# A change to a kernel

A Trainium2 kernel in raw Bass. Each change is traced through the code before it is run; then its result is given, and at the end why.

## The inputs

The reference program's inputs, by name, type and shape:

~~~text
x: float32 [4, 256, 256]
ctx_512: float32 [4, 256, 64]
L0_attn_Wq: float32 [256, 256]
L0_attn_Wk: float32 [256, 256]
L0_attn_Wv: float32 [256, 256]
L0_attn_Wo: float32 [256, 256]
L0_attn_rms_w: float32 [256]
L0_xattn_W_k: float32 [64, 64]
L0_xattn_b_k: float32 [64]
L0_xattn_ln_gamma: float32 [256]
L0_xattn_ln_beta: float32 [256]
L0_ffn_Wr: float32 [256, 8]
L0_ffn_We: float32 [8, 256, 256]
L0_ffn_be: float32 [8, 256]
~~~

## The kernel

This version passes the check below. Parts that the changes do not touch are left out, as marked.

~~~python
from contextlib import ExitStack
import numpy as np
import concourse.bass as bass
from concourse import mybir
F32 = mybir.dt.float32
F32R = mybir.dt.float32r
U32 = mybir.dt.uint32
ALU = mybir.AluOpType
ACT = mybir.ActivationFunctionType
AX_X = mybir.AxisListType.X
P = 128
B, T, D = 4, 256, 256
TILES = T // P
KC = D // P
# ... lines 15 to 20 stand in the diff
UNITS = TILES * E // 2
LN_EPS, RMS_EPS, SIM_EPS = 1e-5, 1e-5, 1e-6
SIM_SCALE = T ** -0.5
FRONT_STEPS, BACK_STEPS = 2, 14
C_IDENT = 0
C_COS = C_IDENT + P
C_SIN = C_COS + TILES * ROT
# ... lines 28 to 34 stand in the diff
    f = np.float32
    start = 2.0 ** (-2.0 ** (-(np.log2(H) - 3)))
    slopes = np.array([start * start ** i for i in range(H)], f)
    r = np.exp(-slopes.astype(np.float64))
    pos = np.arange(P)
    c = np.zeros((P, C_ALL), f)
    c[:, C_IDENT:C_IDENT + P] = np.eye(P, dtype=f)
    freq = (f(1.0 / 1024.0) ** np.linspace(0.0, 1.0, ROT, dtype=f)).astype(f)
    theta = (np.arange(T, dtype=f)[:, None] * freq[None, :]).astype(f).astype(np.float64)
    cos = np.cos(theta).reshape(TILES, P, ROT).transpose(1, 0, 2)
    sin = np.sin(theta).reshape(TILES, P, ROT).transpose(1, 0, 2)
    c[:, C_COS:C_SIN] = cos.reshape(P, -1)
    c[:, C_SIN:C_KDEC] = np.stack([sin, -sin], axis=2).reshape(P, -1)
    c[:, C_KDEC:C_QDEC] = r[None, :] ** (P - 1.0 - pos[:, None])
# ... lines 49 to 65 stand in the diff
    def begin(self, i):
        self.i, self.n = i, 0
    def tick(self):
        self.n += 1
        return 1
    def now(self):
        return self.i * self.each + self.n
def decoder_layer(nc, x, ctx, wq, wk, wv, wo, rms_w, w_k, b_k, ln_gamma, ln_beta, wr, we, be,
                  consts, decay, out):
    with ExitStack() as stack:
        def sb(name, shape, dt=F32):
            return stack.enter_context(nc.sbuf_tensor(name, shape, dt))
# ... lines 78 to 84 stand in the diff
        rms_col = sb("rms_col", [P, KC])
        w_ctx = sb("w_ctx", [DC, DC])
        w_ctxT = sb("w_ctxT", [DC, DC])
        b_ctx = sb("b_ctx", [DC, 1])
        gam = sb("gam", [P, T])
        bet = sb("bet", [P, T])
        w_r = sb("w_r", [P, KC, E])
        w_r_s = [sb(f"w_r_{n}", [P, KC, E], F32R) for n in ("hi", "lo")]
        w_e = sb("w_e", [P, KC, E * D])
        w_e_s = [sb(f"w_e_{n}", [P, KC, E * D], F32R) for n in ("hi", "lo")]
        b_e = sb("b_e", [E, D])
        nhalf = sb("nhalf", [P, 2])
        onescol = sb("onescol", [P, 1])
        ident = cst[:, C_IDENT:C_IDENT + P]
        xin = sb("xin", [P, TILES, D])
        xres = sb("xres", [P, TILES, D])
        cin = sb("cin", [P, TILES, DC])
        ctxT = sb("ctxT", [DC, T])
        kvT = sb("kvT", [DC, T])
        kv = sb("kv", [P, TILES, DC])
        stats = [sb(f"stats{n}", [P, TILES, 6]) for n in range(4)]
        mv = [sb(f"mv{n}", [P, TILES, 2]) for n in range(4)]
        ve = [sb(f"ve{n}", [P, TILES]) for n in range(4)]
        rs = [sb(f"rs{n}", [P, TILES]) for n in range(4)]
        norm = [sb(f"norm{n}", [P, TILES, D]) for n in range(3)]
        h1T = [sb(f"h1T_{n}", [P, KC, T], F32R) for n in ("hi", "lo")]
        qk = sb("qk", [P, TILES, 2 * D])
# ... lines 112 to 123 stand in the diff
        rms_rs = sb("rms_rs", [P, TILES])
        x1 = sb("x1", [P, TILES, D])
        pT = sb("pT", [P, KC, T])
        pkvT = sb("pkvT", [DC, T])
        sim_b = sb("sim_b", [P, TILES])
        z = sb("z", [P, TILES, T])
        zg = sb("zg", [P, TILES, T])
        zb = sb("zb", [P, TILES, T])
        zmax = sb("zmax", [P, TILES])
        nmax = sb("nmax", [P, TILES])
        ez = sb("ez", [P, TILES, T])
        esum = sb("esum", [P, TILES])
        rsum = sb("rsum", [P, TILES])
        x2 = sb("x2", [P, TILES, D])
        h3T = [sb(f"h3T_{n}", [P, KC, T], F32R) for n in ("hi", "lo")]
        lg = sb("lg", [P, TILES, E])
# ... lines 140 to 142 left out
        onehot = sb("onehot", [P, TOP, TILES, E])
# ... lines 144 to 147 left out
        gpart = sb("gpart", [P, TOP, TILES, E])
        gate = sb("gate", [P, TILES, E])
        gateT = sb("gateT", [E, T])
        acc = sb("acc", [P, TILES, D])
        outb = sb("outb", [P, TILES, D])
        bank = [stack.enter_context(nc.psum_tensor(f"bank{n}", [P, 512], F32)) for n in range(6)]
        ebank = [stack.enter_context(nc.psum_tensor(f"ebank{n}", [P, 512], F32)) for n in range(2)]
        s_x, s_ctx = sem("x_loaded"), sem("ctx_loaded")
        s_cst, s_dec, s_wqkv, s_wo, s_wx, s_gb, s_wr, s_be = (
            sem(f"{n}_loaded") for n in ("consts", "decay", "wqkv", "wo", "wctx", "gamma_beta", "wr", "be"))
        s_we = [sem(f"we{k}_loaded") for k in range(KC)]
        s_const = sem("pool_consts_ready")
        s_hi, s_lo = sem("weights_high_parts"), sem("weights_low_parts")
        s_wqkv_hi, s_wqkv_lo = sem("wqkv_high_parts"), sem("wqkv_low_parts")
        v_front, v_back = sem("vector_front_step"), sem("vector_back_step")
        s_wo_scaled = sem("wo_scaled")
        s_wctxT_ps, s_wctxT = sem("wctxT_in_psum"), sem("wctxT_ready")
        s_var = [sem(f"ln{n}_variance") for n in (1, 2, 3)]
        s_rstd = [sem(f"ln{n}_rstd") for n in (1, 2, 3)]
# ... lines 167 to 169 left out
        s_nT_lo = [sem(f"ln{n}_T_low_part") for n in (1, 2, 3)]
        s_xres = sem("residual_copied")
        s_qkv_ps, s_qk, s_v = sem("qkv_in_psum"), sem("qk_on_sbuf"), sem("v_on_sbuf")
        s_rb, s_rot, s_kd = sem("rotary_cross_terms"), sem("rotated"), sem("k_decayed")
        s_qkT_ps, s_qkT, s_qd = sem("qkT_in_psum"), sem("qkT_on_sbuf"), sem("q_decayed")
        s_st_ps, s_st = sem("state_in_psum"), sem("state_masked")
        s_sc_ps, s_sc = sem("scores_in_psum"), sem("scores_decayed")
        s_at_ps, s_at = sem("attention_in_psum"), sem("attention_on_sbuf")
        s_ss, s_y = sem("square_sums"), sem("attention_projected")
        s_rms_var, s_rms_rstd, s_x1 = sem("rms_variance"), sem("rms_rstd"), sem("x1_ready")
        s_c_ps, s_c = sem("context_step_in_psum"), sem("context_step_on_sbuf")
        s_pk_ps, s_pk = sem("pkv_in_psum"), sem("pkv_on_sbuf")
        s_sim = sem("similarity_in_psum")
        s_sv, s_sr, s_sb = sem("sim_variance"), sem("sim_rstd"), sem("sim_shift")
        s_z, s_nm, s_ez, s_x2 = (sem("sim_normalized"), sem("sim_negmax"), sem("sim_exp"), sem("x2_ready"))
        s_lg, s_gd, s_ge, s_gate = sem("logits"), sem("gate_difference"), sem("gate_exp"), sem("gates_ready")
        s_gT_ps, s_gT, s_gb_ps, s_acc = (sem("gatesT_in_psum"), sem("gatesT_on_sbuf"),
                                         sem("expert_bias_in_psum"), sem("accumulator_ready"))
        s_ex, s_exd = sem("expert_pair_in_psum"), sem("expert_products_added")
        s_st0, s_st1 = sem("tile0_stored"), sem("tile1_stored")
# ... lines 190 to 192 left out
            body(1, True, True, False)
            with eng.Fori(2, B) as i:
                body(i, True, True, True)
            body(B, False, True, True)
            body(B + 1, False, False, True)
        @block.sync
        def _(sp):
            def load_x(i):
                sp.dma_start(xin[:], x[i].rearrange("(t p) d -> p t d", p=P)).then_inc(s_x, 16)
# ... lines 202 to 208 stand in the diff
            def body(i, front, back, rest):
                if front and back:
                    sp.wait_ge(s_norm[0], TILES * i)
                    sp.wait_ge(s_xres, i)
# ... lines 213 to 220 stand in the diff
            sp.wait_ge(s_st0, 16 * B)
            sp.wait_ge(s_st1, 16 * B)
        @block.gpsimd
        def _(pool):
            nc.gpsimd.memset(nhalf[:], -0.5).then_inc(s_const, 1)
            nc.gpsimd.memset(onescol[:], 1.0).then_inc(s_const, 1)
            nc.gpsimd.memset(vpad[:], 0.0).then_inc(s_const, 1)
            pool.wait_ge(s_const, 3)
            def rsqrt(dst, src, i, ready, done, each=1):
                pool.wait_ge(ready, each * (i + 1))
                nc.gpsimd.tensor_tensor(dst[:], src[:], nhalf[:], ALU.pow).then_inc(done, 1)
            def body(i, front, back, rest):
                if front:
                    rsqrt(rs[0], ve[0], i, s_var[0], s_rstd[0])
                if back:
                    rsqrt(rs[3], ve[3], i - 1, s_sv, s_sr)
                for t in range(TILES if front else 0):
                    pool.wait_ge(s_qk, TILES * i + t + 1)
                    v = qk[:, t, :].rearrange("p (h a r) -> p h a r", a=2, r=DH // 2)
                    for a in range(2):
                        at = C_SIN + (t * 2 + a) * ROT
# ... lines 242 to 255 stand in the diff
                        nc.gpsimd.tensor_tensor(w_e_s[1][:, c], w_e[:, c], w_e_s[0][:, c].bitcast(F32),
                                                ALU.subtract).then_inc(s_lo, 1)
                if front:
                    rsqrt(rms_rs, rms_ve, i, s_rms_var, s_rms_rstd, TILES)
                    rsqrt(rs[1], ve[1], i, s_var[1], s_rstd[1])
            passes(pool, body)
        @block.scalar
        def _(act):
            act.dma_start(cst[:], consts).then_inc(s_cst, 16)
            act.dma_start(cin[:], ctx[0].rearrange("(t p) d -> p t d", p=P)).then_inc(s_ctx, 16)
# ... lines 266 to 268 left out
            for c in range(KC):
# ... lines 270 to 275 left out
            act.copy(w_qkv_s[0][:], w_qkv[:]).then_inc(s_wqkv_hi, 1)
            act.wait_ge(s_wctxT_ps, 1)
            act.copy(w_ctxT[:], bank[5][0:DC, 0:DC]).then_inc(s_wctxT, 1)
            act.wait_ge(s_cst, 16)
            act.wait_ge(s_wx, 32)
            act.wait_ge(s_const, 3)
            def body(i, front, back, rest):
                j = i - 1
                def transposed(n, b, banks, dst):
                    for t in range(TILES):
# ... lines 286 to 306 stand in the diff
                    vp = vpad[:, t].rearrange("p (k a) n -> p k (a n)", a=2)
                    for a in range(2):
# ... lines 309 to 314 stand in the diff
                        act.activation(z[:, t], bank[4][:, t * T:(t + 1) * T], ACT.Identity, bias=sim_b[:, t:t + 1],
                                       scale=rs[3][:, t:t + 1]).then_inc(s_z, 1)
                if front:
# ... lines 318 to 337 stand in the diff
                    for c in range(KC):
# ... lines 339 to 345 stand in the diff
                    act.copy(gateT[:], ebank[1][0:E, 0:T]).then_inc(s_gT, 1)
                for t in range(TILES if front else 0):
                    act.wait_ge(s_at_ps, TILES * i + t + 1)
                    src = bank[t][:, 0:D].rearrange("p (g n) -> p g n", g=GROUPS)
                    act.activation(sqT[:, t], src, ACT.Square)
                    act.copy(attT[:, t], src).then_inc(s_at, 1)
            passes(act, body)
        @block.vector
        def _(dve):
            vf, vb = Count(FRONT_STEPS), Count(BACK_STEPS)
            def ln_stats(n, src, ready):
                for t in range(TILES):
                    nc.vector.bn_stats(stats[n][:, t, :], src(t))
                dve.drain()
                for t in range(TILES):
                    nc.vector.bn_aggr(mv[n][:, t, :], stats[n][:, t, :])
                dve.drain()
                nc.vector.tensor_scalar(ve[n][:], mv[n][:, :, 1], SIM_EPS if n == 3 else LN_EPS, None,
                                        ALU.add).then_inc(ready, 1)
            def ln_apply(n, src, b):
                dve.wait_ge(s_rstd[n], b + 1)
                for t in range(TILES):
                    nc.vector.tensor_scalar(norm[n][:, t, :], src[:, t, :], mv[n][:, t, 0:1], rs[n][:, t:t + 1],
                                            ALU.subtract, ALU.mult).then_inc(s_norm[n], 1)
            def low_parts(n, b, banks, dst):
                for t in range(TILES):
                    dve.wait_ge(s_nT[n], TILES * b + t + 1)
                    cols = slice(t * P, (t + 1) * P)
                    nc.vector.tensor_tensor(dst[1][:, :, cols], banks[t][:, 0:D].rearrange("p (c n) -> p c n", c=KC),
                                            dst[0][:, :, cols].bitcast(F32), ALU.subtract).then_inc(s_nT_lo[n], 1)
            def add_experts(b, u):
                t, q = divmod(u, E // 2)
                dve.wait_ge(s_ex, UNITS * b + u + 1)
                for k in range(2):
                    e = 2 * q + k
                    last = e == E - 1
                    if last and not (isinstance(b, int) and b == 0):
                        dve.wait_ge(s_st0 if t == 0 else s_st1, 16 * b)
                    nc.vector.scalar_tensor_tensor(
                        out=outb[:, t, :] if last else acc[:, t, :], in0=ebank[q % 2][:, k * D:(k + 1) * D],
                        scalar=gate[:, t, e:e + 1], in1=acc[:, t, :], op0=ALU.mult,
                        op1=ALU.add).then_inc(s_exd, 1)
                    if not last:
                        dve.wait_ge(s_exd, E * TILES * b + 2 * u + k + 1)
            def body(i, front, back, rest):
# ... lines 391 to 393 left out
                def rotate(t):
                    dve.wait_ge(s_qk, TILES * i + t + 1)
                    rows = qk[:, t, :].rearrange("p (h r) -> p h r", r=DH // 2)[:, :, 0:ROT]
                    cos = cst[:, C_COS + t * ROT:C_COS + (t + 1) * ROT].unsqueeze(1).to_broadcast([P, 4 * H, ROT])
                    ra = rot_a[:, t].rearrange("p h a r -> p (h a) r")
                    rb = rot_b[:, t].rearrange("p h a r -> p (h a) r")
                    nc.vector.tensor_tensor(ra, rows, cos, ALU.mult).then_inc(v_front, vf.tick())
                    dve.wait_ge(v_front, vf.now())
                    dve.wait_ge(s_rb, 2 * (TILES * i + t + 1))
                    nc.vector.tensor_tensor(rows, ra, rb, ALU.add).then_inc(s_rot, 1)
                def softmax_input(t):
                    dve.wait_ge(s_z, TILES * j + t + 1)
                    nc.vector.tensor_tensor(zg[:, t], z[:, t], gam[:], ALU.mult)
                    dve.drain()
                    nc.vector.tensor_tensor_reduce(out=zb[:, t], in0=zg[:, t], in1=bet[:], scale=1.0,
                                                   scalar=-3.0e38, op0=ALU.add, op1=ALU.max,
                                                   accum_out=zmax[:, t:t + 1]).then_inc(v_back, vb.tick())
                    dve.wait_ge(v_back, vb.now())
                    nc.vector.tensor_scalar(nmax[:, t:t + 1], zmax[:, t:t + 1], -1.0, None,
                                            ALU.mult).then_inc(s_nm, 1)
                def residual2(t):
                    dve.wait_ge(s_ez, TILES * j + t + 1)
                    nc.vector.reciprocal(rsum[:, t:t + 1], esum[:, t:t + 1]).then_inc(v_back, vb.tick())
                    dve.wait_ge(v_back, vb.now())
# ... lines 418 to 427 stand in the diff
                    dve.drain()
                    for t in range(TILES):
                        nc.vector.max(top[:, t, :], lg[:, t, :]).then_inc(v_back, vb.tick())
                    dve.wait_ge(v_back, vb.now())
                    nc.vector.tensor_tensor(gdiff[:], top[:, :, 1], top[:, :, 0], ALU.subtract).then_inc(s_gd, 1)
                    for t in range(TILES):
                        nc.vector.max_index(idx[:, t, :], top[:, t, :], lg[:, t, :]).then_inc(v_back, vb.tick())
                    dve.wait_ge(v_back, vb.now())
                    nc.vector.tensor_copy(idxf[:], idx[:, :, 0:TOP]).then_inc(v_back, vb.tick())
                    dve.wait_ge(v_back, vb.now())
                    iota = cst[:, C_IOTA:C_IOTA + E].unsqueeze(1).to_broadcast([P, TILES, E])
                    for k in range(TOP):
                        nc.vector.tensor_tensor(onehot[:, k], iota, idxf[:, :, k:k + 1].to_broadcast([P, TILES, E]),
# ... lines 441 to 446 left out
                    nc.vector.tensor_tensor(gw[:, 1, :], gexp[:], gw[:, 0, :], ALU.mult).then_inc(v_back, vb.tick())
                    dve.wait_ge(v_back, vb.now())
                    for k in range(TOP):
                        nc.vector.tensor_tensor(gpart[:, k], onehot[:, k],
                                                gw[:, k, :].unsqueeze(2).to_broadcast([P, TILES, E]),
                                                ALU.mult).then_inc(v_back, vb.tick())
                    dve.wait_ge(v_back, vb.now())
                    nc.vector.tensor_tensor(gate[:], gpart[:, 0], gpart[:, 1], ALU.add).then_inc(s_gate, 1)
                def late(u):
                    if rest:
                        add_experts(i - 2, u)
# ... lines 458 to 467 stand in the diff
                    nc.vector.tensor_tensor(w_qkv_s[1][:], w_qkv[:], w_qkv_s[0][:].bitcast(F32),
# ... lines 469 to 479 stand in the diff
                                                   op0=ALU.mult, op1=ALU.mult).then_inc(s_sb, 1)
                if front and not back:
                    dve.wait_ge(s_wo, 16 * (1 + KC))
                    for c in range(KC):
# ... lines 484 to 490 stand in the diff
                if front:
                    rotate(0)
# ... lines 493 to 507 stand in the diff
                    dve.wait_ge(s_st_ps, i + 1)
# ... lines 509 to 533 stand in the diff
                        nc.vector.tensor_scalar(rms_ve[:, t:t + 1], bank[4 + t][:, 0:1], 1.0 / D, RMS_EPS,
                                                ALU.mult, ALU.add).then_inc(s_rms_var, 1)
                    dve.wait_ge(s_rms_rstd, i + 1)
                    dve.wait_ge(s_xres, i + 1)
                    for t in range(TILES):
                        dve.wait_ge(s_y, TILES * i + t + 1)
                        nc.vector.scalar_tensor_tensor(out=x1[:, t, :], in0=bank[2 + t][:, 0:D],
                                                       scalar=rms_rs[:, t:t + 1], in1=xres[:, t, :],
# ... lines 542 to 550 stand in the diff
                assert (not front or vf.n == vf.each) and (not back or vb.n == vb.each), (vf.n, vb.n)
            passes(dve, body)
        @block.tensor
        def _(pe):
            pe.wait_ge(s_cst, 16)
            pe.wait_ge(s_wx, 32)
            pe.transpose(bank[5][0:DC, 0:DC], w_ctx[:], ident[0:DC, 0:DC]).then_inc(s_wctxT_ps, 1)
            pe.wait_ge(s_wctxT, 1)
            def split_product(dst, a, b, a_cols, b_cols):
                parts = [(0, 0), (1, 0), (0, 1)]
                for n, (ka, kb) in enumerate(parts):
                    for c in range(KC):
                        mm = pe.matmul(dst, a[ka][:, c, a_cols], b[kb][:, c, b_cols],
                                       start=(n == 0 and c == 0), stop=(n == 2 and c == KC - 1))
                return mm
            def transposes(n, b, banks):
                for t in range(TILES):
                    pe.wait_ge(s_norm[n], TILES * b + t + 1)
                    for c in range(KC):
                        mm = pe.transpose(banks[t][:, c * P:(c + 1) * P], norm[n][:, t, c * P:(c + 1) * P], ident)
                    mm.then_inc(s_nT_ps[n], 1)
            def body(i, front, back, rest):
                j = i - 1
                first = isinstance(i, int) and i == 0
                def expert_unit(there, b, u):
                    if not there:
                        return
                    t, q = divmod(u, E // 2)
                    if u == 0:
                        pe.wait_ge(s_acc, b + 1)
                    elif u >= 2:
                        pe.wait_ge(s_exd, 2 * (UNITS * b + u - 1))
                    split_product(ebank[q % 2][:], h3T, w_e_s, slice(t * P, (t + 1) * P),
                                  slice(2 * q * D, 2 * (q + 1) * D)).then_inc(s_ex, 1)
                def qkv(t):
                    pe.wait_ge(s_nT_lo[0], TILES * i + t + 1)
                    cols = slice(t * P, (t + 1) * P)
                    split_product(bank[t][:], h1T, w_qkv_s, cols, slice(0, 2 * D))
                    pe.wait_ge(s_c, 3 * i + 1 + t)
                    split_product(bank[2 + t][:, 0:D], h1T, w_qkv_s, cols, slice(2 * D, 3 * D)).then_inc(s_qkv_ps, 1)
# ... lines 591 to 603 stand in the diff
                    else:
                        pe.wait_ge(s_qd, i + 1)
# ... lines 606 to 616 stand in the diff
                                mm = pe.matmul(bank[t][32 * q:32 * q + 32, g * P:(g + 1) * P],
                                               state[:, g, 32 * q:32 * q + 32], qd[:, g, :], start=False, stop=True)
                    mm.then_inc(s_at_ps, 1)
                def project(t):
                    pe.wait_ge(s_at, TILES * i + t + 1)
                    for g in range(GROUPS):
                        mm = pe.matmul(bank[4 + t][:, 0:1], sqT[:, t, g, :], onescol[:],
                                       start=(g == 0), stop=(g == GROUPS - 1))
                    mm.then_inc(s_ss, 1)
                    for g in range(GROUPS):
                        mm = pe.matmul(bank[2 + t][:, 0:D], attT[:, t, g, :], w_o[:, g, :],
                                       start=(g == 0), stop=(g == GROUPS - 1))
                    mm.then_inc(s_y, 1)
                def late(u):
                    expert_unit(rest, i - 2, u)
# ... lines 632 to 640 stand in the diff
                        pe.wait_ge(s_nT[1], TILES * j + t + 1)
                        for c in range(TILES):
                            mm = pe.matmul(bank[2 + t][0:DC, 0:P], kv[:, c, :], pT[:, c, t * P:(t + 1) * P],
# ... lines 644 to 651 stand in the diff
                if back:
                    for t in range(TILES):
                        pe.wait_ge(s_pk, TILES * j + t + 1)
                        mm = pe.matmul(bank[4][:, t * T:(t + 1) * T], pkvT[:, t * P:(t + 1) * P], kvT[:], start=True, stop=True)
                    mm.then_inc(s_sim, 1)
                late(6)
                if front:
                    if first:
                        pe.wait_ge(s_wqkv_lo, 1)
                    qkv(0)
                    pe.matmul(bank[5][0:DC, 0:T], w_ctxT[:], ctxT[:], start=True, stop=True).then_inc(s_c_ps, 1)
                    qkv(1)
                    for t in range(TILES):
                        mm = pe.transpose(bank[5][:, t * DC:(t + 1) * DC], kvT[:, t * P:(t + 1) * P], ident[0:DC, 0:DC])
                    mm.then_inc(s_c_ps, 1)
                    for t in range(TILES):
                        pe.wait_ge(s_rot, TILES * i + t + 1)
                        for b in range(2 * GROUPS):
                            mm = pe.transpose(bank[t][:, b * P:(b + 1) * P], qk[:, t, b * P:(b + 1) * P], ident)
# ... lines 671 to 677 stand in the diff
                        vg = vg.rearrange("p k (u n) -> p k u n", n=DH)[:, :, 0:4:3, :]
# ... lines 679 to 699 stand in the diff
                    for t in range(TILES):
# ... lines 701 to 707 stand in the diff
                        mm = pe.matmul(ebank[0][:, t * D:(t + 1) * D], gateT[:, t * P:(t + 1) * P], b_e[:],
# ... lines 709 to 722 stand in the diff
_INS = ["x", "ctx_512", "L0_attn_Wq", "L0_attn_Wk", "L0_attn_Wv", "L0_attn_Wo", "L0_attn_rms_w",
        "L0_xattn_W_k", "L0_xattn_b_k", "L0_xattn_ln_gamma", "L0_xattn_ln_beta",
        "L0_ffn_Wr", "L0_ffn_We", "L0_ffn_be"]
def kernel(**inputs):
    import concourse.bacc as _bacc
    from concourse.bass_utils import run_bass_kernel_spmd as _run
    nc = _bacc.Bacc("TRN2", target_bir_lowering=False, num_devices=1)
    arrays, args = {}, []
    small, decay = shape_constants()
    named = [(name, inputs[name]) for name in _INS] + [("consts", small), ("decay", decay)]
    for name, value in named:
        a = np.ascontiguousarray(value)
        arrays[f"in_{name}"] = a
        args.append(nc.dram_tensor(f"in_{name}", a.shape, mybir.dt.from_np(a.dtype), kind="ExternalInput").ap())
    args.append(nc.dram_tensor("out_0", (B, T, D), F32, kind="ExternalOutput").ap())
# ... lines 738 to 740 left out
~~~

## The check

Each version is built for the chip and then run in the instruction-level simulator with its race detector on. The run must end, and the outputs must be finite and agree with the reference within bounds. A version can fail by a data race, a semaphore race, a deadlock, NaN or inf, wrong values, a read of memory that it has not written, or a refusal by the build. The simulator fills memory that was never written with NaN and refuses most reads of bytes that still belong to an earlier tile. The race detector takes semaphore waits and drains, with what follows from them, as order. Queue order serves between TensorE's matmuls and transposes, except in the row-tile case below; on another engine it does not order a compute instruction's write after an earlier compute instruction's read, whatever the distance. It also counts as data races, when nothing orders them, two engines on one PSUM bank and 32-partition quadrant, reads included; two matmuls from different row tiles of one tiling mode into one bank and quadrant; and two Pool instructions in which different Q7 cores both read or both write the same 16 partitions, the cores being counted from each operand's start partition. A wait on an engine's compute instruction covers its earlier compute instructions. Most reads of SBUF or PSUM bytes last written under another tensor's name are refused, padding included.

## Change 1, to the kernel above

~~~diff
--- before.py
+++ after.py
@@ -15,6 +15,7 @@
 H, DH = 16, 16
 GROUPS = H * DH // P
 PAIRS = 4
+QUADS = H // 4
 ROT = DH // 4
 DC = 64
 E, TOP = 8, 2
@@ -28,7 +29,7 @@
 C_KDEC = C_SIN + TILES * 2 * ROT
 C_QDEC = C_KDEC + H
 C_PAR = C_QDEC + GROUPS * P
-C_BLOCK = C_PAR + 2
+C_BLOCK = C_PAR + 4
 C_IOTA = C_BLOCK + P
 C_ALL = C_IOTA + E
 def shape_constants():
@@ -49,17 +50,12 @@
     head_of_row = np.arange(P) // DH
     for g in range(GROUPS):
         c[:, C_QDEC + g * P:C_QDEC + (g + 1) * P] = r[g * 8 + head_of_row][:, None] ** (pos[None, :] + 1.0)
-    c[:, C_PAR:C_BLOCK] = (head_of_row[:, None] % 2) == np.arange(2)[None, :]
+    c[:, C_PAR:C_BLOCK] = (head_of_row[:, None] % 4) == np.arange(4)[None, :]
     c[:, C_BLOCK:C_IOTA] = head_of_row[:, None] == head_of_row[None, :]
     c[:, C_IOTA:] = np.arange(E)[None, :]
     diff = pos[None, :] - pos[:, None]
-    decay = np.zeros((P, PAIRS, GROUPS, 2, P), f)
-    for j in range(PAIRS):
-        for g in range(GROUPS):
-            for par in range(2):
-                rh = r[g * 8 + j * 2 + par]
-                decay[:, j, g, par, :] = np.where(diff >= 0, rh ** np.maximum(diff, 0), 0.0)
-    return c, decay.reshape(P, PAIRS * GROUPS * 2 * P)
+    decay = np.where(diff[:, None, :] >= 0, r[None, :, None] ** np.maximum(diff, 0)[:, None, :], 0.0)
+    return c, decay.astype(f).reshape(P, H * P)
 class Count:
     def __init__(self, each):
         self.each, self.n, self.i = each, 0, 0
@@ -78,7 +74,7 @@
         def sem(name):
             return stack.enter_context(nc.semaphore(name))
         cst = sb("cst", [P, C_ALL])
-        dec = sb("dec", [P, PAIRS, 2 * GROUPS * P])
+        dec = sb("dec", [P, H, P])
         w_qkv = sb("w_qkv", [P, KC, 3 * D])
         w_qkv_s = [sb(f"w_qkv_{n}", [P, KC, 3 * D], F32R) for n in ("hi", "lo")]
         w_o = sb("w_o", [P, KC, D])
@@ -112,12 +108,12 @@
         rot_a = sb("rot_a", [P, TILES, 2 * H, 2, ROT])
         rot_b = sb("rot_b", [P, TILES, 2 * H, 2, ROT])
         vpad = sb("vpad", [P, TILES, H, 2 * DH])
-        qx = sb("qx", [P, TILES, GROUPS, 2, P])
+        qx = sb("qx", [P, TILES, GROUPS, 4, P])
         kT = sb("kT", [P, TILES, GROUPS, P])
         kd = sb("kd", [P, D])
         qd = sb("qd", [P, GROUPS, P])
         state = sb("state", [P, GROUPS, P])
-        probs = sb("probs", [P, TILES, PAIRS, 2 * GROUPS * P])
+        probs = sb("probs", [P, TILES, H, P])
         attT = sb("attT", [P, TILES, GROUPS, P])
         sqT = sb("sqT", [P, TILES, GROUPS, P])
         rms_ve = sb("rms_ve", [P, TILES])
@@ -202,7 +198,7 @@
             load_x(0)
             for n, w in enumerate((wq, wk, wv)):
                 sp.dma_start(w_qkv[:, :, n * D:(n + 1) * D], w.rearrange("(c p) n -> p c n", p=P)).then_inc(s_wqkv, 16)
-            sp.dma_start(dec[:], decay.rearrange("p (j n) -> p j n", j=PAIRS)).then_inc(s_dec, 16)
+            sp.dma_start(dec[:], decay.rearrange("p (h n) -> p h n", h=H)).then_inc(s_dec, 16)
             for c in range(KC):
                 sp.dma_start(w_e[:, c].rearrange("p (e f) -> p e f", e=E),
                              we.rearrange("e (c p) f -> p c e f", p=P)[:, c]).then_inc(s_we[c], 16)
@@ -213,8 +209,9 @@
                     load_x(i)
                     sp.wait_ge(s_c_ps, 3 * (i - 1) + 1)
                     sp.dma_start(cin[:], ctx[i].rearrange("(t p) d -> p t d", p=P)).then_inc(s_ctx, 16)
-                for there, b, t, done in ((rest, i - 2, 1, s_st1), (back, i - 1, 0, s_st0)):
-                    if there:
+                for t, done in ((0, s_st0), (1, s_st1)):
+                    if rest:
+                        b = i - 2
                         sp.wait_ge(s_exd, E * (TILES * b + t + 1))
                         sp.dma_start(out[b].rearrange("(t p) d -> p t d", p=P)[:, t, :], outb[:, t, :]).then_inc(done, 16)
             passes(sp, body)
@@ -242,14 +239,14 @@
                         sin = cst[:, at:at + ROT].unsqueeze(1).to_broadcast([P, 2 * H, ROT])
                         nc.gpsimd.tensor_tensor(rot_b[:, t, :, a, :], v[:, :, 1 - a, 0:ROT], sin,
                                                 ALU.mult).then_inc(s_rb, 1)
-                if back:
-                    rsqrt(rs[2], ve[2], i - 1, s_var[2], s_rstd[2])
                 if front:
                     pool.wait_ge(s_rot, TILES * i + 1)
                     kdec = cst[:, C_KDEC:C_KDEC + H].unsqueeze(2).to_broadcast([P, H, DH])
                     nc.gpsimd.tensor_tensor(kd[:].rearrange("p (h d) -> p h d", h=H),
                                             qk[:, 0, D:].rearrange("p (h d) -> p h d", h=H), kdec,
                                             ALU.mult).then_inc(s_kd, 1)
+                if back:
+                    rsqrt(rs[2], ve[2], i - 1, s_var[2], s_rstd[2])
                 if front and not back:
                     for c in range(KC):
                         pool.wait_ge(s_hi, 1 + c + 1)
@@ -286,21 +283,6 @@
                         act.wait_ge(s_nT_ps[n], TILES * b + t + 1)
                         act.copy(dst[:, :, t * P:(t + 1) * P],
                                  banks[t][:, 0:D].rearrange("p (c n) -> p c n", c=KC)).then_inc(s_nT[n], 1)
-                if front:
-                    act.wait_ge(s_x, 16 * (i + 1))
-                    if back:
-                        act.wait_ge(s_x1, TILES * i)
-                    act.copy(xres[:], xin[:]).then_inc(s_xres, 1)
-                if back:
-                    transposed(1, j, bank[4:6], pT)
-                    for t in range(TILES):
-                        act.wait_ge(s_pk_ps, TILES * j + t + 1)
-                        act.activation(pkvT[:, t * P:(t + 1) * P], bank[2 + t][0:DC, 0:P], ACT.Copy,
-                                       scale=SIM_SCALE).then_inc(s_pk, 1)
-                if front:
-                    transposed(0, i, bank[0:2], h1T[0])
-                    act.wait_ge(s_c_ps, 3 * i + 1)
-                    act.copy(ctxT[:], bank[5][0:DC, 0:T]).then_inc(s_c, 1)
                 def values_queries_keys(t):
                     act.wait_ge(s_qkv_ps, TILES * i + t + 1)
                     act.copy(qk[:, t, :], bank[t][:]).then_inc(s_qk, 1)
@@ -309,6 +291,33 @@
                         o = nc.scalar.copy(vp[:, :, a * 48:a * 48 + DH],
                                            bank[2 + t][:, 0:D].rearrange("p (k a n) -> p k a n", a=2, n=DH)[:, :, a, :])
                     o.then_inc(s_v, 1)
+                def softmax_exp(t):
+                    act.wait_ge(s_nm, TILES * j + t + 1)
+                    act.activation(ez[:, t], zb[:, t], ACT.Exp, bias=nmax[:, t:t + 1],
+                                   accum_out=esum[:, t:t + 1]).then_inc(s_ez, 1)
+                def head_queries(t):
+                    act.wait_ge(s_qkT_ps, TILES * i + t + 1)
+                    act.copy(kT[:, t], bank[t][:, D:].rearrange("p (g n) -> p g n", g=GROUPS))
+                    for k in range(4):
+                        o = act.activation(qx[:, t, :, k, :], bank[t][:, 0:D].rearrange("p (g n) -> p g n", g=GROUPS),
+                                           ACT.Copy, scale=cst[:, C_PAR + k:C_PAR + k + 1])
+                    o.then_inc(s_qkT, 1)
+                if back:
+                    transposed(1, j, bank[4:6], pT)
+                if front:
+                    transposed(0, i, bank[0:2], h1T[0])
+                if back:
+                    for t in range(TILES):
+                        act.wait_ge(s_pk_ps, TILES * j + t + 1)
+                        act.activation(pkvT[:, t * P:(t + 1) * P], bank[2 + t][0:DC, 0:P], ACT.Copy,
+                                       scale=SIM_SCALE).then_inc(s_pk, 1)
+                if front:
+                    act.wait_ge(s_c_ps, 3 * i + 1)
+                    act.copy(ctxT[:], bank[5][0:DC, 0:T]).then_inc(s_c, 1)
+                    act.wait_ge(s_x, 16 * (i + 1))
+                    if back:
+                        act.wait_ge(s_x1, TILES * i)
+                    act.copy(xres[:], xin[:]).then_inc(s_xres, 1)
                 if back:
                     act.wait_ge(s_sb, i)
                     for t in range(TILES):
@@ -318,20 +327,17 @@
                     values_queries_keys(0)
                     act.wait_ge(s_c_ps, 3 * i + 2)
                     act.activation(kvT[:], bank[5][0:DC, 0:T], ACT.Identity, bias=b_ctx[:]).then_inc(s_c, 1)
+                for t in range(TILES if back else 0):
+                    softmax_exp(t)
+                if front:
                     values_queries_keys(1)
-                for t in range(TILES if back else 0):
-                    act.wait_ge(s_nm, TILES * j + t + 1)
-                    act.activation(ez[:, t], zb[:, t], ACT.Exp, bias=nmax[:, t:t + 1],
-                                   accum_out=esum[:, t:t + 1]).then_inc(s_ez, 1)
-                if front:
                     act.wait_ge(s_c_ps, 3 * i + 3)
                     act.copy(kv[:], bank[5][:, 0:TILES * DC].rearrange("p (t d) -> p t d", t=TILES)).then_inc(s_c, 1)
-                    for t in range(TILES):
-                        act.wait_ge(s_qkT_ps, TILES * i + t + 1)
-                        for par in range(2):
-                            act.activation(qx[:, t, :, par, :], bank[t][:, 0:D].rearrange("p (g n) -> p g n", g=GROUPS),
-                                           ACT.Copy, scale=cst[:, C_PAR + par:C_PAR + par + 1])
-                        act.copy(kT[:, t], bank[t][:, D:].rearrange("p (g n) -> p g n", g=GROUPS)).then_inc(s_qkT, 1)
+                    head_queries(0)
+                if back:
+                    transposed(2, j, ebank, h3T[0])
+                if front:
+                    head_queries(1)
                 if front and not back:
                     act.wait_ge(s_wr, 16)
                     act.copy(w_r_s[0][:], w_r[:]).then_inc(s_hi, 1)
@@ -339,7 +345,6 @@
                         act.wait_ge(s_we[c], 16)
                         act.copy(w_e_s[0][:, c], w_e[:, c]).then_inc(s_hi, 1)
                 if back:
-                    transposed(2, j, ebank, h3T[0])
                     act.wait_ge(s_gd, i)
                     act.activation(gexp[:], gdiff[:], ACT.Exp).then_inc(s_ge, 1)
                     act.wait_ge(s_gT_ps, i)
@@ -418,10 +423,11 @@
                     nc.vector.scalar_tensor_tensor(out=x2[:, t, :], in0=ez[:, t], scalar=rsum[:, t:t + 1],
                                                    in1=x1[:, t, :], op0=ALU.mult, op1=ALU.add).then_inc(s_x2, 1)
                 def decay_scores(t):
-                    for q in range(PAIRS):
-                        dve.wait_ge(s_sc_ps, PAIRS * (TILES * i + t) + q + 1)
-                        nc.vector.tensor_tensor(probs[:, t, q, :], bank[2 + q][:], dec[:, q, :],
-                                                ALU.mult).then_inc(s_sc, 1)
+                    for n in range(QUADS):
+                        dve.wait_ge(s_sc_ps, QUADS * (TILES * i + t) + n + 1)
+                        nc.vector.tensor_tensor(probs[:, t, 4 * n:4 * n + 4, :],
+                                                bank[2 + n][:].rearrange("p (h n) -> p h n", h=4),
+                                                dec[:, 4 * n:4 * n + 4, :], ALU.mult).then_inc(s_sc, 1)
                 def route():
                     dve.wait_ge(s_lg, i)
                     nc.vector.tensor_copy(lg[:], ebank[0][:, 0:TILES * E].rearrange("p (t e) -> p t e", e=E))
@@ -458,10 +464,11 @@
                 def soon(u):
                     if back:
                         add_experts(j, u)
-                late(4)
                 if front:
                     dve.wait_ge(s_x, 16 * (i + 1))
                     ln_stats(0, lambda t: xin[:, t, :], s_var[0])
+                late(4)
+                if front:
                     ln_apply(0, xin, i)
                 if front and not back:
                     dve.wait_ge(s_wqkv_hi, 1)
@@ -469,11 +476,12 @@
                                             ALU.subtract).then_inc(s_wqkv_lo, 1)
                     dve.wait_ge(s_cst, 16)
                 late(5)
+                if front:
+                    low_parts(0, i, bank[0:2], h1T)
                 if back:
                     dve.wait_ge(s_sim, i)
                     ln_stats(3, lambda t: bank[4][:, t * T:(t + 1) * T], s_sv)
-                if front:
-                    low_parts(0, i, bank[0:2], h1T)
+                late(6)
                 if back:
                     dve.wait_ge(s_sr, i)
                     nc.vector.scalar_tensor_tensor(out=sim_b[:], in0=mv[3][:, :, 0], scalar=-1.0, in1=rs[3][:],
@@ -484,7 +492,6 @@
                         nc.vector.tensor_scalar(w_o[:, c, :], w_o[:, c, :], rms_col[:, c:c + 1], None,
                                                 ALU.mult).then_inc(s_wo_scaled, 1)
                     dve.wait_ge(s_gb, 32)
-                late(6)
                 if back:
                     softmax_input(0)
                     softmax_input(1)
@@ -493,15 +500,23 @@
                 if back:
                     residual2(0)
                     residual2(1)
+                    dve.wait_ge(s_x2, TILES * i)
+                    ln_stats(2, lambda t: x2[:, t, :], s_var[2])
                 if front:
                     rotate(1)
                 late(7)
                 if back:
-                    dve.wait_ge(s_x2, TILES * i)
-                    ln_stats(2, lambda t: x2[:, t, :], s_var[2])
                     ln_apply(2, x2, j)
                 if front:
+                    if not back:
+                        dve.wait_ge(s_dec, 16)
+                if back:
+                    low_parts(2, j, ebank, h3T)
+                if front:
+                    decay_scores(0)
                     dve.wait_ge(s_qkT, TILES * i + 2)
+                    if back:
+                        dve.wait_ge(s_at_ps, TILES * i)
                     nc.vector.tensor_tensor(qd[:], bank[1][:, 0:D].rearrange("p (g n) -> p g n", g=GROUPS),
                                             cst[:, C_QDEC:C_QDEC + D].rearrange("p (g n) -> p g n", g=GROUPS),
                                             ALU.mult).then_inc(s_qd, 1)
@@ -509,25 +524,19 @@
                     nc.vector.tensor_tensor(state[:], bank[0][:, 0:D].rearrange("p (g n) -> p g n", g=GROUPS),
                                             cst[:, C_BLOCK:C_BLOCK + P].unsqueeze(1).to_broadcast([P, GROUPS, P]),
                                             ALU.mult).then_inc(s_st, 1)
-                if front:
-                    if not back:
-                        dve.wait_ge(s_dec, 16)
-                    decay_scores(0)
-                if back:
-                    low_parts(2, j, ebank, h3T)
+                if back:
                     route()
                 if front and not back:
                     dve.wait_ge(s_hi, 1)
                     nc.vector.tensor_tensor(w_r_s[1][:], w_r[:], w_r_s[0][:].bitcast(F32), ALU.subtract).then_inc(s_lo, 1)
+                if front:
+                    decay_scores(1)
                 if back:
                     dve.wait_ge(s_gb_ps, i)
                     nc.vector.tensor_tensor(acc[:], x2[:], ebank[0][:].rearrange("p (t n) -> p t n", t=TILES),
                                             ALU.add).then_inc(s_acc, 1)
                     dve.wait_ge(s_acc, i)
-                if front:
-                    decay_scores(1)
                 soon(0)
-                soon(1)
                 if front:
                     for t in range(TILES):
                         dve.wait_ge(s_ss, TILES * i + t + 1)
@@ -542,9 +551,10 @@
                                                        op0=ALU.mult, op1=ALU.add).then_inc(s_x1, 1)
                     dve.wait_ge(s_x1, TILES * i + 2)
                     ln_stats(1, lambda t: x1[:, t, :], s_var[1])
+                soon(1)
+                if front:
+                    ln_apply(1, x1, i)
                 soon(2)
-                if front:
-                    ln_apply(1, x1, i)
                 soon(3)
                 if not front and not back:
                     return
@@ -591,13 +601,13 @@
                 def scores(t):
                     pe.wait_ge(s_qkT, TILES * i + t + 1)
                     for g in range(GROUPS):
-                        for q in range(PAIRS):
-                            if g == 0 and t > 0:
-                                pe.wait_ge(s_sc, PAIRS * (TILES * i + t - 1) + q + 1)
-                            mm = pe.matmul(bank[2 + q][:, g * D:(g + 1) * D], kT[32 * q:32 * q + 32, t, g, :],
-                                           qx[32 * q:32 * q + 32, t, g, :, :], start=True, stop=True)
-                            if g == GROUPS - 1:
-                                mm.then_inc(s_sc_ps, 1)
+                        for half in range(2):
+                            n = 2 * g + half
+                            if t > 0:
+                                pe.wait_ge(s_sc, QUADS * (TILES * i + t - 1) + n + 1)
+                            rows = slice(64 * half, 64 * half + 64)
+                            pe.matmul(bank[2 + n][:], kT[rows, t, g, :], qx[rows, t, g, :, :],
+                                      start=True, stop=True).then_inc(s_sc_ps, 1)
                 def attend(t):
                     if t == 0:
                         pe.wait_ge(s_st, i + 1)
@@ -606,11 +616,11 @@
                     for g in range(GROUPS):
                         for par in range(2):
                             for q in range(PAIRS):
-                                if g == 0 and par == 0:
-                                    pe.wait_ge(s_sc, PAIRS * (TILES * i + t) + q + 1)
                                 h = g * 8 + q * 2 + par
+                                if h % 4 == 0:
+                                    pe.wait_ge(s_sc, QUADS * (TILES * i + t) + h // 4 + 1)
                                 mm = pe.matmul(bank[t][32 * q:32 * q + 32, g * P:(g + 1) * P], vpad[:, t, h, :],
-                                               probs[:, t, q, (2 * g + par) * P:(2 * g + par + 1) * P],
+                                               probs[:, t, h, :],
                                                start=(par == 0), stop=(par == 1 and t == 0))
                         if t == 1:
                             for q in range(PAIRS):
@@ -632,9 +642,12 @@
                 def soon(u):
                     expert_unit(back, j, u)
                 late(4)
+                late(5)
                 if back:
                     transposes(1, j, bank[4:6])
-                late(5)
+                if front:
+                    pe.wait_ge(s_ctx, 16 * (i + 1))
+                    transposes(0, i, bank[0:2])
                 if back:
                     pe.wait_ge(s_c, 3 * i)
                     for t in range(TILES):
@@ -644,8 +657,6 @@
                                            start=(c == 0), stop=(c == TILES - 1))
                         mm.then_inc(s_pk_ps, 1)
                 if front:
-                    pe.wait_ge(s_ctx, 16 * (i + 1))
-                    transposes(0, i, bank[0:2])
                     for t in range(TILES):
                         mm = pe.transpose(bank[5][0:DC, t * P:(t + 1) * P], cin[:, t, :], ident)
                     mm.then_inc(s_c_ps, 1)
@@ -671,7 +682,22 @@
                         mm.then_inc(s_qkT_ps, 1)
                         if t == 0:
                             late(7)
-                    pe.wait_ge(s_qkT, TILES * i + 1)
+                else:
+                    late(7)
+                if back:
+                    if rest:
+                        pe.wait_ge(s_exd, 2 * UNITS * j)
+                    transposes(2, j, ebank)
+                if front:
+                    pe.wait_ge(s_c, 3 * i + 3)
+                    scores(0)
+                if back:
+                    pe.wait_ge(s_lo, 1 + KC)
+                    for t in range(TILES):
+                        pe.wait_ge(s_nT_lo[2], TILES * j + t + 1)
+                        mm = split_product(ebank[0][:, t * E:(t + 1) * E], h3T, w_r_s, slice(t * P, (t + 1) * P), slice(0, E))
+                    mm.then_inc(s_lg, 1)
+                if front:
                     pe.wait_ge(s_kd, i + 1)
                     for g in range(GROUPS):
                         vg = vpad[:, 0].rearrange("p (k a) n -> p k (a n)", a=2)[:, g * PAIRS:(g + 1) * PAIRS]
@@ -679,21 +705,8 @@
                         mm = pe.matmul(bank[0][:, g * P:(g + 1) * P], kd[:, g * P:(g + 1) * P], vg,
                                        start=True, stop=True)
                     mm.then_inc(s_st_ps, 1)
-                    pe.wait_ge(s_c, 3 * i + 3)
-                    scores(0)
-                else:
-                    late(7)
-                if back:
-                    pe.wait_ge(s_lo, 1 + KC)
-                    if rest:
-                        pe.wait_ge(s_exd, 2 * UNITS * j)
-                    transposes(2, j, ebank)
-                    for t in range(TILES):
-                        pe.wait_ge(s_nT_lo[2], TILES * j + t + 1)
-                        mm = split_product(ebank[0][:, t * E:(t + 1) * E], h3T, w_r_s, slice(t * P, (t + 1) * P), slice(0, E))
-                    mm.then_inc(s_lg, 1)
-                if front:
                     scores(1)
+                    attend(0)
                 if back:
                     pe.wait_ge(s_be, 16)
                     pe.wait_ge(s_gate, i)
@@ -701,7 +714,7 @@
                         mm = pe.transpose(ebank[1][0:E, t * P:(t + 1) * P], gate[:, t, :], ident)
                     mm.then_inc(s_gT_ps, 1)
                 if front:
-                    attend(0)
+                    attend(1)
                 if back:
                     pe.wait_ge(s_gT, i)
                     for t in range(TILES):
@@ -709,14 +722,12 @@
                                        start=True, stop=True)
                     mm.then_inc(s_gb_ps, 1)
                 if front:
-                    attend(1)
+                    pe.wait_ge(s_wo_scaled, KC)
+                    project(0)
                 soon(0)
+                if front:
+                    project(1)
                 soon(1)
-                if front:
-                    pe.wait_ge(s_wo_scaled, KC)
-                    pe.wait_ge(s_sc, PAIRS * TILES * (i + 1))
-                    project(0)
-                    project(1)
                 soon(2)
                 soon(3)
             passes(pe, body)
~~~

### Trace

1. Hunks in diff order.
 - Constants: `QUADS = 4`; the parity mask grows to 4 columns; `decay` becomes [P, H*P].
 - Tiles: `dec` [P,H,P], `qx` with 4 copies, `probs` [P,TILES,H,P].
 - SP: both output stores go under `rest` with `b = i - 2`.
 - Pool: `rsqrt(rs[2])` follows `kd`.
 - ACT: `xres`, `pkvT`, softmax exp, `transposed(2)` and the query masking are reordered; `head_queries` writes four `qx` copies.
 - DVE: `decay_scores` by quads; `late`, `soon`, `low_parts(0)`, `ln_stats(2)`, `low_parts(2)`, `route` and `decay_scores(1)` move; a wait on `s_at_ps` is added.
 - PE: `scores` uses 64-row tiles into banks 2 to 5; `attend` waits by quad; `transposes(2)`, the logits, the state product and `project` move; two waits go.

2. Head indexing. Row p of group g holds head 8g + p//16. For n = 2g + half, rows 64·half to 64·half+63 hold heads 4n to 4n+3, and mask `head_of_row % 4 == k` leaves head 4n+k in copy k. The matmul gives 4·128 = 512 fp32 columns, one 2 KiB bank, with column block k equal to head 4n+k. `dec[:, 4n:4n+4, :]` is indexed by h with `r[h] ** diff`, the old values. `attend` reads `probs[:, t, h, :]`. For g=1, n=3, half=1, k=2: head 14 in all places. The indices agree.

3. Does `attend` wait for every quad? With par=0: q=0 gives h=8g, waiting for n=2g; q=2 gives h=8g+4, waiting for n=2g+1. Heads 2 and 6 come after their quad's wait, and par=1 comes later still. Values at i=0, t=1: 5, 6, 7, 8, against DVE's increments 5 to 8. All eight are met.

4. Row tiles. Could the two 64-row tiles meet in one bank? Banks are 2+n: half 0 uses banks 2 and 4, half 1 uses 3 and 5, so no two share a bank within a tile. The Trainium skill's PSUM page forbids different row tiles in one bank × quadrant at once. The second tile waits `QUADS*(TILES*i+t-1)+n+1`, so the bank has been read. Bank 5 earlier holds the `kvT` transposes (K=64, rows 0), and half 1 writes it only after `s_c, 3*i+3`, ACT's read. Operand starts 0 and 64 are legal tile positions per the skill's TensorE page.

5. Banks 2 to 4 before `scores(0)`. Its wait `s_qkT, 2i+1` is raised by `head_queries(0)`, which on ACT follows the z activations (bank 4) and both value copies (banks 2, 3). DVE's `ln_stats(3)` read of bank 4 precedes `s_sv`, `s_sr`, `s_sb`, z. Covered.

6. Removed `pe.wait_ge(s_qkT, TILES*i+1)` before the state product in bank 0: `scores(0)` now comes earlier on PE and carries that wait. Removed `s_sc` wait before `project`: `attend(1)` precedes it on PE and waits up to 8(i+1), so banks 2 to 5 have been read. Both removals are closed.

7. `probs` and `qd` reuse. `decay_scores(0)` stands before the new `s_at_ps` wait. Can it overwrite `probs` still read by the previous `attend`? It waits `s_sc_ps` from a PE matmul later than that `attend`, which covers it. `qd` and `state` have the same cover plus the explicit wait. `qd` reads bank 1 after `s_qkT` 2i+2, and `attend(1)` writes it after `s_qd`.

8. Stores. In pass i, `soon(3)` writes `outb[:,0]` for b=i-1 after `s_st0` ≥ 16(i-1). SP stores batch i-2, tile 0, in pass i: that is store number i-1. At i=2 the wait is 16, and SP's pass 2 stores batch 0 after loads that need only pass 1 signals and `s_exd` ≥ 8, reached in pass 1. At i=4 (no front) the wait is 48, and batches 0 to 2 are stored by then. `late(7)` at i=5 waits `s_st1` 48, satisfied by pass 4. At pass 5 SP stores batch 3. Totals 16·B. No cycle.

9. The start of a pass. DVE waits `s_x` before `late(4)`. SP's `load_x(i)` follows its pass i-1 stores, which need `late(7)` of pass i-1, already earlier on DVE. PE runs units 4 and 5 (unit 5 needs unit 3 consumed, done), `transposes(1)`, `transposes(0)`, then pk, cin, sim. ACT takes the transposes in that order, then pkvT and ctxT. DVE's `low_parts(0)` now precedes the `s_sim` wait, and PE reaches sim without it. cin's bank 5 write follows pk, which waits `s_nT[1]` for both tiles, so ACT has read bank 5. `qkv(0)` writes bank 2 after `s_c` 3i+1, and ACT raises that after both pkvT reads.

10. Middle of a pass. ACT's `values_queries_keys(1)` now follows both exps, which need `softmax_input`; those need only z. Pool's second rotary product needs `s_qk` 2i+2 before `kd` and rs[2]. DVE has `rotate(0)`, residuals and `ln_stats(2)` before `rotate(1)`, with only ACT's exps and Pool's first product required. `kd` needs `rotate(0)` only, so rs[2] arrives for `ln_apply(2)`. PE's `late(7)` lies between the two qkT transposes and needs only tile 0 rotated. No cycle here.

11. Back half. PE: `transposes(2)`, `scores(0)`, logits, state, `scores(1)`, `attend(0)`, gates, `attend(1)`, bias. ACT: `head_queries(0)`, `transposed(2)`, `head_queries(1)`, gate exp. DVE: `low_parts(2)`, decay(0), qd, state, route, decay(1), acc. Logits need `low_parts(2)`, earlier than decay(0); route needs the logits, already issued; `attend(1)` needs decay(1), which needs route, which needs no attend. ACT's gate copy precedes its `s_at_ps` waits. Every wait points backward.

12. Expert banks. `transposes(2)` writes `ebank` after `s_exd` ≥ 16j, all of batch i-2, so nobody reads the banks. Logits in ebank 0 wait for tile 0's low part; the gate transposes in ebank 1 come after tile 1's. `soon(0)` waits `s_acc`; `soon(1)` follows PE's `s_gT` wait. h3T is rewritten only after PE transposes later than `late(7)`. `acc` is rewritten behind `s_gb_ps`, which follows the `s_exd` wait.

13. Space and operands: `qx` grows by 4 KiB per partition; the visible tiles come to roughly 170 KiB, far below 208 KiB. `qx` blocks are all written before `s_qkT`. The DVE product takes one PSUM input and one SBUF input, which is legal. ACT's scale columns 0 to 3 exist in `cst`. `v_back` ticks keep their number.

14. Every suspicion has a closing line. The riskiest new access is PE's `project` write into banks still possibly read by `decay_scores(1)`; `attend(1)`'s `s_sc` waits close it. Left-out lines (passes' head, some ACT setup) carry a small remainder of risk. The forecast is a pass.

Verdict before the run: it passes the check (chance of passing: 89 in 100).

### Result

The version passed the check.

## Why change 1 passed

A near version failed with a data race:

~~~text
PsumBankConflict: PSUM bank conflict (core 0): Activation READ(bank1) and the earlier DVE READ(bank1) both use PSUM bank 1, partitions 0-31, and nothing orders them: the earlier instruction is DVE instruction #17 and engine Activation is only synchronized with DVE instructions through #16.
Prior Instruction I-486 : DVE TensorTensor wait:S[qkT_in_psum]>=2 out=[dt.float32@qd_set:[[256, 128], [1, 256]]] in=[dt.float32@bank1_set:[[512, 128], [1, 256]], dt.float32@cst_set+168:[[564, 128], [1, 256]]] op=AluOpType.mult  update:S[q_decayed]++1
[cut]
~~~

From that version to this one:

~~~diff
--- before.py
+++ after.py
@@ -509,5 +509,11 @@
                     ln_apply(2, x2, j)
                 if front:
-                    dve.wait_ge(s_qkT_ps, TILES * i + 2)
+                    if not back:
+                        dve.wait_ge(s_dec, 16)
+                if back:
+                    low_parts(2, j, ebank, h3T)
+                if front:
+                    decay_scores(0)
+                    dve.wait_ge(s_qkT, TILES * i + 2)
                     if back:
                         dve.wait_ge(s_at_ps, TILES * i)
@@ -515,10 +521,4 @@
                                             cst[:, C_QDEC:C_QDEC + D].rearrange("p (g n) -> p g n", g=GROUPS),
                                             ALU.mult).then_inc(s_qd, 1)
-                    if not back:
-                        dve.wait_ge(s_dec, 16)
-                if back:
-                    low_parts(2, j, ebank, h3T)
-                if front:
-                    decay_scores(0)
                     dve.wait_ge(s_st_ps, i + 1)
                     nc.vector.tensor_tensor(state[:], bank[0][:, 0:D].rearrange("p (g n) -> p g n", g=GROUPS),
~~~

The place where the near version broke is bank 1 after the query and key transposes. `head_queries(1)` reads it five times on ACT: the `kT` copy and four masked `qx` activations. DVE's `qd` product reads columns 0 to 255, as the four activations do; the `kT` copy reads the other half of the bank. Two engines on one bank and quadrant need an order even when both only read: the check states this, and the Trainium skill's PSUM page measures ScalarE-read with VectorE-read as a collision on trn2.

`dve.wait_ge(s_qkT, TILES * i + 2)` supplies the order. `s_qkT` rises on the last masked copy, whose wait covers ACT's earlier reads.

The near version waited on `s_qkT_ps` instead. That shows only that PE has filled bank 1, so ACT and DVE were released together. Its message names DVE TensorTensor I-486 with `wait:S[qkT_in_psum]>=2`, writing `qd`, against an Activation read of bank 1 on partitions 0-31. The ACT side is likely `head_queries(1)`; its instruction is cut off.

Moving `decay_scores(0)` ahead would not replace the wait: of `s_qkT` its scores need only 2i+1, which is tile 0. The kernel before the change already held the `s_qkT` wait, then raised by the `kT` copy that came last.

The trace in hindsight. The forecast was right. Steps 4 to 7, 11 and 12 carry most of the verdict: row tiles in separate banks, the cover for the removed waits, and the backward-pointing waits.

The decisive pair was only brushed. Step 7 says "`qd` reads bank 1 after `s_qkT` 2i+2" but uses it for `attend(1)`'s write, never testing it against ACT's reads in `head_queries(1)`. Step 14 ranks `project` as riskiest instead.

The pass settles, for the simulator, the small doubt over `passes` and the ACT setup, which step 14 left to omitted lines. Step 13's space total was an estimate over visible tiles.

To carry over. When PSUM evacuation is reordered or split over ScalarE and VectorE, check that the second reader of a bank and quadrant is ordered after the first reader's last read, by semaphore waits and drains or what follows from them, not merely after the matmul or transpose that filled it.
